# A change to a kernel

A Trainium2 kernel in raw Bass. Each change is traced through the code before it is run; then its result is given, and at the end why.

## The inputs

From the reference program:

~~~python
kernel_name = 'mk_macaron_d1_jaxref_r8_e4ce5d'
~~~

The reference program's inputs, by name, type and shape:

~~~text
L0_attn_x: float32 [2, 512, 256]
L0_attn_ln1_g: float32 [256]
L0_attn_ln1_b: float32 [256]
L0_attn_ln2_g: float32 [256]
L0_attn_ln2_b: float32 [256]
L0_attn_tm_decay: float32 [256]
L0_attn_tm_first: float32 [256]
L0_attn_tm_mk: float32 [1, 1, 256]
L0_attn_tm_mv: float32 [1, 1, 256]
L0_attn_tm_mr: float32 [1, 1, 256]
L0_attn_Wk: float32 [256, 256]
L0_attn_Wv: float32 [256, 256]
L0_attn_Wr: float32 [256, 256]
L0_attn_Wo: float32 [256, 256]
L0_attn_cm_mk: float32 [1, 1, 256]
L0_attn_cm_mr: float32 [1, 1, 256]
L0_attn_Wkey: float32 [1024, 256]
L0_attn_Wval: float32 [256, 1024]
L0_attn_Wcr: float32 [256, 256]
L0_ffn_router_w: float32 [8, 256]
L0_ffn_shared_gate: float32 [176, 256]
L0_ffn_shared_up: float32 [176, 256]
L0_ffn_shared_down: float32 [256, 176]
L0_ffn_w_gate: float32 [8, 176, 256]
L0_ffn_w_up: float32 [8, 176, 256]
L0_ffn_w_down: float32 [8, 256, 176]
~~~

## The kernel

This version passes the check below. Parts that the changes do not touch are left out, as marked.

~~~python
from contextlib import ExitStack
import concourse.bass as bass
import numpy as np
from concourse import mybir
B, S, H = 2, 512, 256
E, I, TOPK = 8, 176, 2
FF = 4 * H
P = 128
T = S // P
KH = H // P
EC = E * I // P
SC = 2
SR = I // SC
CC = EC + SC
MC = FF // P
GW = 104
ROUTER_AT = 96
LN_OF_PASS = [0, 1, 6, 7]
LN_OF_MIX = [2, 4]
LN_OF_CHAN = [3, 5]
BLOCK_OF_LN = [0, 1, 0, 0, 1, 1, 0, 1]
EPS = 1e-5
# ... lines 23 to 30 left out
def ring_steps():
    def experts(j, lo, hi):
        return [("expert", j, c) for c in range(lo, hi)]
    def shared(j, s):
        return [("shared", j, s)]
    def mix(w, b):
        return [(w, b, 0)]
    def key(b, lo, hi):
# ... lines 39 to 46 stand in the diff
            + experts(3, 0, 6) + shared(3, 1) + experts(3, 6, EC))
RING = ring_steps()
STEP = {step: n for n, step in enumerate(RING)}
ACT_READS = {"shared": 1, "expert": 1, "r": 2, "k": 0, "v": 0, "key": 2}
DVE_READS = {"shared": 1, "expert": 1, "r": 0, "k": 2, "v": 2, "key": 2}
def act_reads(n):
    return sum(ACT_READS[kind] + (kind == "shared" and i == 0) for kind, _, i in RING[:n + 1])
def dve_reads(n):
    return sum(DVE_READS[kind] for kind, _, _ in RING[:n + 1])
def macaron_kernel(nc, x_d, expert_gu_d, expert_down_d, shared_gu_d, shared_down_d,
                   rkv_d, wo_d, cr_d, key_d, val_d, vec_d, ident_d, tie_d, out_d):
# ... lines 58 to 60 left out
    with ctx:
        def sb(name, shape, dt=f32):
            return ctx.enter_context(nc.sbuf_tensor(name, shape, dt))
        def sem(name):
            return ctx.enter_context(nc.semaphore(name))
        expert_gu = sb("expert_gu", [P, EC, 2, KH, P], bf16)
        expert_down = sb("expert_down", [P, EC, H], bf16)
# ... lines 68 to 76 left out
        vec = sb("vec", [P, NVEC, KH])
        first_rel = sb("first_rel", [P, KH])
# ... lines 79 to 85 stand in the diff
        normed = sb("normed", [P, B, T, H])
        stats = sb("stats", [P, 8, T, 6])
# ... lines 88 to 93 stand in the diff
        hT = sb("hT", [P, KH, S + 1])
        delta = sb("delta", [P, KH, S])
        mixed = sb("mixed", [P, 3, KH, S])
        key_in = sb("key_in", [P, KH, S])
        cr_in = sb("cr_in", [P, KH, S])
        logitsT = sb("logitsT", [P, S])
        row_max = sb("row_max", [P, B, T])
        shifted = sb("shifted", [P, B, T, E])
        sig_neg = sb("sig_neg", [P, B, T, E])
        weight = sb("weight", [P, B, T, E])
        row_sum = sb("row_sum", [P, B, T])
        row_inv = sb("row_inv", [P, B, T])
# ... lines 106 to 108 left out
        comb = sb("comb", [P, T, E, 32], bf16)
        combT = sb("combT", [P, 2, S], bf16)
        sig_bf = sb("sig_bf", [P, 2, S], bf16)
        inner = sb("inner", [P, EC, S], bf16)
        shared_inner = sb("shared_inner", [SR, B, SC, S])
        ww_rel = sb("ww_rel", [P, KH, S])
        e2 = sb("e2", [P, KH, S])
        e2_inv = sb("e2_inv", [P, KH, S])
        sig_r = sb("sig_r", [P, KH, S])
        sig_cr = sb("sig_cr", [P, T, H])
        silu = sb("silu", [P, MC, S])
        key_stage = mixed[:, 0:2, :, :].rearrange("p a k s -> p (a k s)")
        shared_gu = sig_r[:].rearrange("p k s -> p (k s)")[:, 0:SC * 2 * KH * GW]
        comb_all = silu[:].rearrange("p m s -> p (m s)").bitcast(bf16)[:, 0:EC * S].rearrange("p (c s) -> p c s", s=S)
        sig_f = cr_in[0:SR]
        sig_key = inner[:, EC - 4:EC, :].rearrange("p c s -> p (c s)").bitcast(f32).rearrange("p (n s) -> p n s", s=S)
        rwkv = ww_rel
        bank = [ctx.enter_context(nc.psum_tensor(f"bank{n}", [P, S], f32)) for n in range(8)]
        OUT, TR = 4, 6
        def ring_bank(n, side):
            return bank[2 * side + n % 2]
        def tok(n, t):
# ... lines 131 to 137 stand in the diff
        GROUPS = [(0, 2), (2, 5), (5, 8), (8, 11)]
        gu_loaded = [sem(f"gu_loaded{n}") for n in range(len(GROUPS))]
# ... lines 140 to 146 left out
        consts_ready = sem("consts_ready")
        shared_lo_ready = sem("shared_lo_ready")
        bn_done = sem("bn_done")
# ... lines 150 to 164 stand in the diff
        key_in_ready = sem("key_in_ready")
        cr_in_ready = sem("cr_in_ready")
        key_in_lo_ready = sem("key_in_lo_ready")
        rwkv_ready = sem("rwkv_ready")
# ... lines 169 to 174 stand in the diff
        hT_copied = sem("hT_copied")
        exp_ready = sem("exp_ready")
        combT_ready = sem("combT_ready")
        act_read_ring = sem("act_read_ring")
        e2_ready = sem("e2_ready")
        key_in_hi_ready = sem("key_in_hi_ready")
# ... lines 181 to 186 stand in the diff
        key_w_lo_ready = sem("key_w_lo_ready")
        gain_ready = sem("gain_ready")
# ... lines 189 to 194 left out
        wo_made = sem("wo_made")
        cr_made = sem("cr_made")
# ... lines 197 to 209 stand in the diff
            sp.dma_start(key_stage, key_d).then_inc(key_loaded, 16)
            sp.dma_start(rkv_w[:, :, :, :], rkv_d).then_inc(rkv_loaded, 16)
            sp.dma_start(wo_w[:, :, :], wo_d).then_inc(wo_loaded, 16)
            sp.dma_start(cr_w[:, :, :], cr_d).then_inc(cr_loaded, 16)
            sp.dma_start(val_w[:, :, :], val_d).then_inc(val_loaded, 16)
            for b in range(B):
                for q in range(2):
                    sp.wait_ge(ffn_done, 2 * (2 + b) + q + 1)
                    sp.dma_start(out_d[b].rearrange("(t p) h -> p t h", p=P)[:, 2 * q:2 * q + 2, :],
                                 X1[:, b, 2 * q:2 * q + 2, :]).then_inc(stored, 16)
            sp.wait_ge(stored, 16 * 2 * B)
        @block.gpsimd
# ... lines 222 to 235 stand in the diff
                    pool.wait_ge(x12_ready, B)
                for c in range(lo, hi):
                    if j > 0:
                        pool.wait_ge(inner_ready, (j - 1) * EC + c + 1)
                    low, rows, high = expert_rows(c)
                    def row(e):
                        return combT[32 * (e % 4):32 * (e % 4) + 1, e // 4, :]
                    if high is not None:
                        g.partition_broadcast(comb_all[:, c, :], row(high)).then_inc(bcast_first, 1)
                        firsts[0] += 1
                        pool.wait_ge(bcast_first, firsts[0])
                        g.partition_broadcast(comb_all[0:rows, c, :], row(low),
                                              channels=rows).then_inc(bcast_ready, 1)
                    else:
                        g.partition_broadcast(comb_all[:, c, :], row(low)).then_inc(bcast_ready, 1)
                    pool.wait_ge(bcast_ready, j * EC + c + 1)
            def split_key_weights():
                pool.wait_ge(key_loaded, 16)
                kh, kl = (w[:, :, :].rearrange("p k m -> p (k m)") for w in (key_hi, key_lo))
                for n in range(4):
                    cols = slice(n * S, (n + 1) * S)
                    g.tensor_scalar(kh[:, cols], key_stage[:, cols], 1.0, None, ALU.mult).then_inc(key_w_hi_ready, 1)
                for n in range(4):
                    cols = slice(n * S, (n + 1) * S)
                    pool.wait_ge(key_w_hi_ready, n + 1)
                    g.tensor_tensor(kl[:, cols], key_stage[:, cols], kh[:, cols].bitcast(f32),
                                    ALU.subtract).then_inc(key_w_lo_ready, 1)
            def r_over_b(b):
                for k in range(KH):
                    pool.wait_ge(e2_ready, 4 * b + 2 * k + 2)
                    g.tensor_tensor(e2_inv[:, k, :], e2_inv[:, k, :], sig_r[:, k, :], ALU.mult).then_inc(gain_ready, 1)
# ... lines 267 to 273 stand in the diff
                if n == 0:
                    pool.wait_ge(half_ready, 1)
# ... lines 276 to 286 stand in the diff
            add_x1(0)
            r_over_b(1)
            inv_std(5)
            inv_std(6)
            add_x1(1)
# ... lines 292 to 297 stand in the diff
            a = nc.scalar.activation
            def filled(n, side):
                act.wait_ge(ring_filled, 2 * n + side + 1)
            def copy_actT(j):
                for k in range(KH):
                    act.wait_ge(transposed, KH * LN_OF_PASS[j] + k + 1)
                    a(actT_bf[:, j % 2, k, :], bank[TR + k][:, :], ACT.Copy).then_inc(actT_bf_ready, 1)
                for k in range(KH):
                    a(actT_hi[:, j % 2, k, :], bank[TR + k][:, :], ACT.Copy).then_inc(actT_copied, 1)
            def copy_hT(i, gain, offset):
                for k in range(KH):
                    act.wait_ge(transposed, KH * (i + 2) + k + 1)
                    if i in (1, 3):
                        act.wait_ge(mixed_ready, 3 * (i + 1))
                    if i == 2:
# ... lines 313 to 318 stand in the diff
                a(weight[:, j % 2], shifted[:, j % 2], ACT.Sigmoid).then_inc(exp_ready, 1)
            def copy_combT(j):
                act.wait_ge(combT_made, j + 1)
                if j:
                    act.wait_ge(bcast_ready, j * EC)
                a(combT[:].rearrange("p h s -> p (h s)"), bank[TR + 1][:, :].bitcast(bf16),
                  ACT.Copy).then_inc(combT_ready, 1)
            def expert(j, c):
                n = STEP["expert", j, c]
                filled(n, 0)
                a(sig_bf[:, n % 2, :], ring_bank(n, 0)[:, :], ACT.Sigmoid).then_inc(act_read_ring, 1)
            def shared(j, s):
                n = STEP["shared", j, s]
                filled(n, 0)
                if s == 0:
                    a(logitsT[ROUTER_AT:ROUTER_AT + E, :], ring_bank(n, 0)[ROUTER_AT:ROUTER_AT + E, :],
                      ACT.Copy).then_inc(act_read_ring, 1)
                a(sig_f[:, n % 2, :], ring_bank(n, 0)[0:SR, :], ACT.Sigmoid).then_inc(act_read_ring, 1)
# ... lines 337 to 343 left out
            def k_exp(b):
                n = STEP["k", b, 0]
                for k in range(KH):
                    act.wait_ge(dve_read_ring, dve_reads(n) - KH + k + 1)
                    a(e2[:, k, :], ww_rel[:, k, :], ACT.Exp).then_inc(e2_ready, 1)
                    a(e2_inv[:, k, :], ww_rel[:, k, :], ACT.Exp, scale=-1.0).then_inc(e2_ready, 1)
            def cr_sigmoid(b):
                for q in range(2):
# ... lines 352 to 354 left out
                    a(pair_of(sig_cr, q), bank[TR + q][:, :], ACT.Sigmoid).then_inc(sig_cr_ready, 1)
# ... lines 356 to 359 left out
            def key(b, i):
                n = STEP["key", b, i]
                if (b, i) > (0, 0):
                    last = STEP[("key", b, i - 1) if i else ("key", b - 1, MC // 2 - 1)]
                    act.wait_ge(dve_read_ring, dve_reads(last))
# ... lines 365 to 370 left out
            def experts(j, lo, hi):
                for c in range(lo, hi):
                    expert(j, c)
# ... lines 374 to 403 stand in the diff
            key(0, 3)
# ... lines 405 to 415 left out
            experts(2, 0, 4)
            shared(2, 1)
            experts(2, 4, 7)
# ... lines 419 to 426 stand in the diff
            experts(3, 6, EC)
        @block.vector
        def _(dve):
# ... lines 430 to 433 left out
            def take_stats(q, src, tiles=range(T)):
                b = BLOCK_OF_LN[q]
                for t in tiles:
                    v.bn_stats(stats[:, q, t, :], src[:, b, t, :]).then_inc(bn_done, 1)
                for t in tiles:
# ... lines 439 to 462 stand in the diff
                    v.tensor_tensor(actT_lo[:, j % 2, k, :], bank[TR + k][:, :],
                                    actT_hi[:, j % 2, k, :].bitcast(f32), ALU.subtract).then_inc(actT_lo_ready, 1)
            def shift_logits(j):
                b = j % 2
                dve.wait_ge(logits_made, j + 1)
                logits = bank[TR][:, 0:T * E].rearrange("p (t e) -> p t e", e=E)
                v.tensor_reduce(row_max[:, b, :], logits, AX.X, ALU.max).then_inc(max_ready, 1)
                dve.wait_ge(max_ready, j + 1)
                v.tensor_tensor(shifted[:, b], logits, row_max[:, b, :].unsqueeze(2).broadcast_to([P, T, E]),
                                ALU.subtract).then_inc(shift_ready, 1)
            def combine_weights(j, lo, hi):
                b = j % 2
                w = weight[:, b]
                for part in range(lo, hi):
                    if part == 0:
                        dve.wait_ge(exp_ready, j + 1)
                        v.reciprocal(sig_neg[:, b], sig_neg[:, b]).then_inc(soft_step, 1)
                        continue
                    dve.wait_ge(soft_step, (PARTS - 1) * j + part)
                    if part == 1:
                        v.tensor_tensor(w, w, sig_neg[:, b], ALU.mult).then_inc(soft_step, 1)
                    if part == 2:
                        v.tensor_reduce(row_sum[:, b, :], w, AX.X, ALU.add).then_inc(soft_step, 1)
                    if part == 3:
                        v.reciprocal(row_inv[:, b, :], row_sum[:, b, :]).then_inc(soft_step, 1)
                    if part == 4:
                        v.tensor_tensor(w, w, row_inv[:, b, :].unsqueeze(2).broadcast_to([P, T, E]),
                                        ALU.mult).then_inc(soft_step, 1)
                    if part == 5:
                        v.tensor_tensor(pair[:, :, :, :], w.unsqueeze(2).broadcast_to([P, T, E, E]),
                                        w.unsqueeze(3).broadcast_to([P, T, E, E]), ALU.subtract).then_inc(soft_step, 1)
                    if part == 6:
                        v.tensor_tensor(beats[:, :, :, :], pair[:, :, :, :],
                                        tie[:, :, :].unsqueeze(1).broadcast_to([P, T, E, E]),
                                        ALU.is_ge).then_inc(soft_step, 1)
                    if part == 7:
                        v.tensor_reduce(rank[:, :, :], beats[:, :, :, :], AX.X, ALU.add).then_inc(soft_step, 1)
                    if part == 8:
                        if j:
                            dve.wait_ge(combT_made, j)
                        v.scalar_tensor_tensor(comb[:, :, :, 0], rank[:, :, :], float(TOPK), w,
                                               ALU.is_lt, ALU.mult).then_inc(comb_ready, 1)
            def expert(j, c):
                n = STEP["expert", j, c]
                dve.wait_ge(act_read_ring, act_reads(n))
                filled(n, 1)
                v.tensor_tensor(inner[:, c, :], sig_bf[:, n % 2, :], ring_bank(n, 1)[:, :],
                                ALU.mult).then_inc(dve_read_ring, 1)
            def shared(j, s):
                n = STEP["shared", j, s]
                dve.wait_ge(act_read_ring, act_reads(n))
                filled(n, 1)
                v.tensor_tensor(shared_inner[:, j % 2, s, :], sig_f[:, n % 2, :], ring_bank(n, 1)[0:SR, :],
                                ALU.mult).then_inc(dve_read_ring, 1)
            def times_comb(j, lo, hi=None):
                for c in range(lo, lo + 1 if hi is None else hi):
                    dve.wait_ge(bcast_ready, j * EC + c + 1)
                    dve.wait_ge(dve_read_ring, dve_reads(STEP["expert", j, c]))
                    v.tensor_tensor(inner[:, c, :], inner[:, c, :], comb_all[:, c, :], ALU.mult).then_inc(inner_ready, 1)
# ... lines 522 to 535 stand in the diff
                    deltas[0] += 1
                    dve.wait_ge(hT_copied, deltas[0])
                    v.tensor_tensor(delta[:, k, :], hT[:, k, 1:S + 1], hT[:, k, 0:S], ALU.subtract).then_inc(delta_ready, 1)
            def mix_into(dst, m, k):
                return v.scalar_tensor_tensor(dst, delta[:, k, :], vec[:, m, k:k + 1], hT[:, k, 0:S], ALU.mult, ALU.add)
            def mix(b, w):
                if b == 0 and w == 0:
                    dve.wait_ge(key_w_lo_ready, 4)
                if b:
                    dve.wait_ge(ring_filled, 2 * STEP["rkv"[w], b - 1, 0] + 2)
                for k in range(KH):
                    dve.wait_ge(delta_ready, KH * 2 * b + k + 1)
                    mix_into(mixed[:, w, k, :], (MIX_R, MIX_K, MIX_V)[w], k).then_inc(mixed_ready, 1)
            def key_part(b):
# ... lines 550 to 552 left out
                for k in range(KH):
                    filled(n, k)
                    v.tensor_scalar(ww_rel[:, k, :], ring_bank(n, k)[:, :], first_rel[:, k:k + 1], 0.0,
                                    ALU.add, ALU.min).then_inc(dve_read_ring, 1)
            def wkv_part(b):
                n = STEP["v", b, 0]
                for k in range(KH):
                    filled(n, k)
                    dve.wait_ge(e2_ready, 4 * b + 2 * k + 1)
                    v.tensor_tensor(e2[:, k, :], e2[:, k, :], ring_bank(n, k)[:, :], ALU.mult).then_inc(dve_read_ring, 1)
                for k in range(KH):
                    dve.wait_ge(dve_read_ring, dve_reads(n) - KH + k + 1)
                    dve.wait_ge(gain_ready, KH * b + k + 1)
                    v.tensor_tensor(rwkv[:, k, :], e2[:, k, :], e2_inv[:, k, :], ALU.mult).then_inc(rwkv_ready, 1)
            def add_time_mix(b):
                for q in range(2):
                    dve.wait_ge(wo_made, 2 * b + q + 1)
                    dve.wait_ge(n2_ready, T * (b + 1))
                    v.tensor_tensor(pair_of(X2[:, b], q), bank[TR + q][:, :], pair_of(X2[:, b], q),
# ... lines 572 to 577 stand in the diff
                    mix_into(key_in[:, k, :], CMIX_K, k).then_inc(key_in_ready, 1)
# ... lines 579 to 584 left out
            def split_key_in(b):
                for k in range(KH):
                    dve.wait_ge(key_in_hi_ready, KH * b + k + 1)
                    v.tensor_tensor(actT_lo[:, b, k, :], key_in[:, k, :], actT_hi[:, b, k, :].bitcast(f32),
                                    ALU.subtract).then_inc(key_in_lo_ready, 1)
            def key_silu(b, i):
                n = STEP["key", b, i]
                for side in range(2):
# ... lines 593 to 598 left out
                    v.tensor_tensor(silu[:, m, :], sig_key[:, side, :], ring_bank(n, side)[:, :],
                                    ALU.mult).then_inc(dve_read_ring, 1)
            def finish_chan(b, q):
                dve.wait_ge(val_made, 2 * b + q + 1)
                dve.wait_ge(sig_cr_ready, 2 * b + q + 1)
                s = pair_of(sig_cr, q)
                v.tensor_tensor(s, s, bank[OUT + q][:, :], ALU.mult).then_inc(y_ready, 1)
                dve.wait_ge(y_ready, 2 * b + q + 1)
                dve.wait_ge(x12_ready, b + 1)
# ... lines 608 to 627 stand in the diff
            v.tensor_tensor(shared_gu_lo[:].rearrange("p s g k m -> p (s g k m)"), shared_gu,
                            shared_gu_hi[:].rearrange("p s g k m -> p (s g k m)").bitcast(f32),
                            ALU.subtract).then_inc(shared_lo_ready, 1)
            dve.wait_ge(consts_ready, 5)
            norm(1, X)
# ... lines 633 to 642 stand in the diff
            shared(0, 1)
            combine_weights(0, 6, PARTS)
            experts(0, 5, 7)
# ... lines 646 to 693 stand in the diff
            mix(1, 1)
            mix(1, 2)
            key_part(1)
# ... lines 697 to 703 stand in the diff
            mix_cr(1)
            mix_key(1)
# ... lines 706 to 712 stand in the diff
            key_silu(1, 2)
# ... lines 714 to 717 left out
            combine_weights(2, 0, PARTS)
            finish_chan(1, 0)
# ... lines 720 to 726 stand in the diff
            experts(2, 4, 7)
            split_actT(3)
# ... lines 729 to 740 stand in the diff
            finish_ffn(2, 1)
            experts(3, 0, 6)
            shared(3, 1)
            times_comb(3, 0, 3)
            for c in range(6, EC):
                expert(3, c)
                times_comb(3, c - 3)
            times_comb(3, 8, EC)
            finish_ffn(3, 0)
            finish_ffn(3, 1)
        @block.tensor
        def _(pe):
            mm = nc.tensor.matmul
# ... lines 754 to 759 left out
            def transpose_ln(q):
                b = BLOCK_OF_LN[q]
# ... lines 762 to 768 left out
                for k in range(KH):
                    for t in range(T):
                        if k == 0:
                            pe.wait_ge(normed_ready, T * q + t + 1)
                        last = nc.tensor.transpose(bank[TR + k][:, t * P:(t + 1) * P],
                                                   normed[:, b, t, k * P:(k + 1) * P], ident[:, :])
                    last.then_inc(transposed, 1)
            def transpose_logits(j):
# ... lines 777 to 779 left out
                for t in range(T):
                    last = nc.tensor.transpose(bank[TR][:, t * E:(t + 1) * E], logitsT[rows, t * P:(t + 1) * P],
                                               ident[rows, rows])
                last.then_inc(logits_made, 1)
            def transpose_comb(j):
                pe.wait_ge(comb_ready, j + 1)
                out = bank[TR + 1][:, :].bitcast(bf16)
                for h in range(2):
                    for t in range(T):
                        src = comb[:, t, 4 * h:4 * h + 4, :].rearrange("p e c -> p (e c)")
                        last = nc.tensor.transpose(out[:, h * S + t * P:h * S + (t + 1) * P], src, ident_bf[:, :])
                last.then_inc(combT_made, 1)
            def split_product(out, w_hi, w_lo, x_hi, x_lo):
                for k in range(KH):
                    for i, (w, x) in enumerate(((w_hi, x_hi), (w_hi, x_lo), (w_lo, x_hi))):
                        last = mm(out, w(k), x(k), start=(k == 0 and i == 0), stop=(k == KH - 1 and i == 2))
                return last
            def expert(j, c):
                n = STEP["expert", j, c]
                ring_free(n)
                if j == 0 and c in [lo for lo, _ in GROUPS]:
                    pe.wait_ge(gu_loaded[[lo for lo, _ in GROUPS].index(c)], 16)
                pe.wait_ge(actT_bf_ready, KH * (j + 1))
                for side in range(2):
                    for k in range(KH):
                        last = mm(ring_bank(n, side)[:, :], expert_gu[:, c, side, k, :], actT_bf[:, j % 2, k, :],
                                  start=(k == 0), stop=(k == KH - 1))
                    last.then_inc(ring_filled, 1)
            def shared(j, s):
                n = STEP["shared", j, s]
                ring_free(n)
                pe.wait_ge(actT_lo_ready, KH * (j + 1))
                for side in range(2):
                    rows = GW if (s, side) == (0, 0) else SR
                    split_product(ring_bank(n, side)[0:rows, :],
                                  lambda k: shared_gu_hi[:, s, side, k, 0:rows], lambda k: shared_gu_lo[:, s, side, k, 0:rows],
                                  lambda k: actT_hi[:, j % 2, k, :], lambda k: actT_lo[:, j % 2, k, :],
                                  ).then_inc(ring_filled, 1)
# ... lines 818 to 824 stand in the diff
                        pe.wait_ge(down_loaded, 16)
                        pe.wait_ge(shared_down_loaded, 16)
                    pe.wait_ge(dve_read_ring, dve_reads(STEP["shared", j, 1]))
                for t in (2 * q, 2 * q + 1):
                    cols = slice(t * P, (t + 1) * P)
                    for s in range(SC):
                        mm(tok(OUT, t), shared_inner[:, j % 2, s, cols], shared_down[:, s, :], start=(s == 0), stop=False)
                    for c in range(EC):
                        if t == 0:
                            pe.wait_ge(inner_ready, j * EC + c + 1)
                        last = mm(tok(OUT, t), inner[:, c, cols], expert_down[:, c, :], start=False, stop=(c == EC - 1))
                last.then_inc(down_made, 1)
            def rkv(w, b):
# ... lines 838 to 842 left out
                for m in range(KH):
                    for k in range(KH):
                        last = mm(ring_bank(n, m)[:, :], rkv_w[:, w, k, m * P:(m + 1) * P], mixed[:, w, k, :],
                                  start=(k == 0), stop=(k == KH - 1))
                    last.then_inc(ring_filled, 1)
            def project_out(b):
# ... lines 849 to 852 left out
                for t in range(T):
                    for k in range(KH):
                        last = mm(tok(TR, t), rwkv[:, k, t * P:(t + 1) * P], wo_w[:, k, :],
                                  start=(k == 0), stop=(k == KH - 1))
                    if t % 2:
                        last.then_inc(wo_made, 1)
            def chan_r(b):
# ... lines 860 to 863 left out
                for t in range(T):
                    for k in range(KH):
                        last = mm(tok(TR, t), cr_in[:, k, t * P:(t + 1) * P], cr_w[:, k, :],
                                  start=(k == 0), stop=(k == KH - 1))
                    if t % 2:
                        last.then_inc(cr_made, 1)
            def key(b, i):
# ... lines 871 to 875 left out
                for side in range(2):
                    ms = slice((2 * i + side) * P, (2 * i + side + 1) * P)
                    split_product(ring_bank(n, side)[:, :], lambda k: key_hi[:, k, ms], lambda k: key_lo[:, k, ms],
                                  lambda k: actT_hi[:, b, k, :], lambda k: actT_lo[:, b, k, :]).then_inc(ring_filled, 1)
            def value(b, i):
                for m in (2 * i, 2 * i + 1):
                    pe.wait_ge(dve_read_ring, dve_reads(STEP["key", b, i]) - 1 + m % 2)
# ... lines 883 to 889 stand in the diff
                        last = mm(tok(OUT, t), silu[:, m, t * P:(t + 1) * P], val_w[:, m, :],
                                  start=(m == 0 and t % 2 == 0), stop=(m == MC - 1), skip_group_check=True)
                        if m == MC - 1 and t == 1:
                            last.then_inc(val_made, 1)
                    last.then_inc(val_made if m == MC - 1 else val_step, 1)
# ... lines 895 to 901 stand in the diff
            shared(0, 0)
            expert(0, 2)
# ... lines 904 to 913 stand in the diff
            expert(0, 8)
            transpose_logits(1)
            experts(0, 9, EC)
# ... lines 917 to 935 stand in the diff
            value(0, 0)
# ... lines 937 to 979 left out
def kernel(**inputs):
# ... lines 981 to 985 left out
    down = a["ffn_w_down"].transpose(0, 2, 1).reshape(EC, P, H).transpose(1, 0, 2)
# ... lines 987 to 1016 left out
~~~

## The check

Each version is built for the chip and then run in the instruction-level simulator with its race detector on. The run must end, and the outputs must be finite and agree with the reference within bounds. A version can fail by a data race, a semaphore race, a deadlock, NaN or inf, wrong values, a read of memory that it has not written, or a refusal by the build. The simulator fills memory that was never written with NaN and refuses most reads of bytes that still belong to an earlier tile.

## Change 1, to the kernel above

~~~diff
--- before.py
+++ after.py
@@ -39,8 +39,7 @@
         return [("key", b, i) for i in range(lo, hi)]
     return (experts(0, 0, 2) + shared(0, 0) + experts(0, 2, 5) + shared(0, 1) + experts(0, 5, 8) + shared(1, 0)
             + experts(0, 8, EC)
-            + experts(1, 0, 9) + mix("r", 0) + experts(1, 9, 10) + mix("k", 0) + experts(1, 10, EC) + mix("v", 0)
-            + shared(1, 1)
+            + experts(1, 0, 9) + shared(1, 1) + mix("r", 0) + experts(1, 9, 10) + mix("k", 0) + experts(1, 10, EC) + mix("v", 0)
             + key(0, 0, 2) + mix("r", 1) + mix("k", 1) + mix("v", 1) + key(0, 2, 4)
             + key(1, 0, 4) + shared(2, 0)
             + experts(2, 0, 4) + shared(2, 1) + experts(2, 4, 8) + shared(3, 0) + experts(2, 8, EC)
@@ -79,7 +78,7 @@
         ident = sb("ident", [P, P])
         ident_bf = sb("ident_bf", [P, P], bf16)
         tie = sb("tie", [P, E, E])
-        minus_half = sb("minus_half", [P, 2, T])
+        minus_half = sb("minus_half", [P, T])
         X = sb("X", [P, B, T, H])
         X1 = sb("X1", [P, B, T, H])
         X2 = sb("X2", [P, B, T, H])
@@ -88,6 +87,7 @@
         mv = sb("mv", [P, 8, T, 2])
         var_eps = sb("var_eps", [P, 8, 2, T])
         rstd = sb("rstd", [P, 8, 2, T])
+        offset = sb("offset", [P, B, T])
         actT_hi = sb("actT_hi", [P, B, KH, S], f32r)
         actT_lo = sb("actT_lo", [P, B, KH, S], f32r)
         actT_bf = sb("actT_bf", [P, B, KH, S], bf16)
@@ -131,7 +131,9 @@
             return bank[n + t // 2][:, (t % 2) * H:(t % 2 + 1) * H]
         def pair_of(buf, q):
             return buf[:, 2 * q:2 * q + 2, :].rearrange("p t h -> p (t h)")
-        x_loaded = [sem(f"x_loaded{b}") for b in range(B)]
+        x0_loaded = [sem(f"x0_loaded{h}") for h in range(2)]
+        x1_loaded = sem("x1_loaded")
+        ident_loaded = sem("ident_loaded")
         consts_loaded = sem("consts_loaded")
         shared_loaded = sem("shared_loaded")
         shared_down_loaded = sem("shared_down_loaded")
@@ -150,15 +152,14 @@
         aggr_done = sem("aggr_done")
         var_ready = sem("var_ready")
         normed_ready = sem("normed_ready")
-        n2_ready = sem("n2_ready")
         actT_lo_ready = sem("actT_lo_ready")
+        offset_ready = sem("offset_ready")
         max_ready = sem("max_ready")
         shift_ready = sem("shift_ready")
         soft_step = sem("soft_step")
         comb_ready = sem("comb_ready")
         dve_read_ring = sem("dve_read_ring")
         inner_ready = sem("inner_ready")
-        ffn_sum = sem("ffn_sum")
         ffn_done = sem("ffn_done")
         delta_ready = sem("delta_ready")
         mixed_ready = sem("mixed_ready")
@@ -169,6 +170,7 @@
         x2_ready = sem("x2_ready")
         y_ready = sem("y_ready")
         chan_done = sem("chan_done")
+        n2_ready = sem("n2_ready")
         shared_hi_ready = sem("shared_hi_ready")
         actT_bf_ready = sem("actT_bf_ready")
         actT_copied = sem("actT_copied")
@@ -181,6 +183,8 @@
         sig_cr_ready = sem("sig_cr_ready")
         half_ready = sem("half_ready")
         rstd_ready = sem("rstd_ready")
+        inner_rstd_ready = sem("inner_rstd_ready")
+        half_residual_ready = sem("half_residual_ready")
         bcast_first = sem("bcast_first")
         bcast_ready = sem("bcast_ready")
         key_w_hi_ready = sem("key_w_hi_ready")
@@ -197,13 +201,15 @@
         val_step = sem("val_step")
         val_made = sem("val_made")
         block = ctx.enter_context(nc.Block())
+        def x_half(b, h):
+            return x_d[b].rearrange("(t p) h -> p t h", p=P)[:, 2 * h:2 * h + 2, :]
         @block.sync
         def _(sp):
-            for t in range(T):
-                sp.dma_start(X[:, 0, t, :], x_d[0, t * P:(t + 1) * P, :]).then_inc(x_loaded[0], 16)
-            sp.dma_start(X[:, 1, :, :], x_d[1].rearrange("(t p) h -> p t h", p=P)).then_inc(x_loaded[1], 16)
+            for h in range(2):
+                sp.dma_start(X[:, 0, 2 * h:2 * h + 2, :], x_half(0, h)).then_inc(x0_loaded[h], 16)
+            sp.dma_start(ident[:, :], ident_d).then_inc(ident_loaded, 16)
             sp.dma_start(shared_gu, shared_gu_d).then_inc(shared_loaded, 16)
-            sp.dma_start(ident[:, :], ident_d).then_inc(consts_loaded, 16)
+            sp.dma_start(X[:, 1, :, :], x_d[1].rearrange("(t p) h -> p t h", p=P)).then_inc(x1_loaded, 16)
             sp.dma_start(vec[:, :, :], vec_d).then_inc(consts_loaded, 16)
             sp.dma_start(tie[:, :, :], tie_d).then_inc(consts_loaded, 16)
             sp.dma_start(shared_down[:, :, :], shared_down_d).then_inc(shared_down_loaded, 16)
@@ -222,14 +228,24 @@
         def _(pool):
             g = nc.gpsimd
             def inv_std(q):
-                n = 2 if q in LN_OF_MIX else 1
-                pool.wait_ge(var_ready, q + 1)
-                g.tensor_tensor(rstd[:, q, 0:n, :], var_eps[:, q, 0:n, :], minus_half[:, 0:n, :],
-                                ALU.pow).then_inc(rstd_ready, 1)
+                for h in range(2):
+                    tiles = slice(2 * h, 2 * h + 2)
+                    pool.wait_ge(var_ready, 2 * q + h + 1)
+                    g.tensor_tensor(rstd[:, q, 0, tiles], var_eps[:, q, 0, tiles], minus_half[:, tiles],
+                                    ALU.pow).then_inc(rstd_ready, 1)
+                if q in LN_OF_MIX:
+                    g.tensor_tensor(rstd[:, q, 1, :], var_eps[:, q, 1, :], minus_half[:, :],
+                                    ALU.pow).then_inc(inner_rstd_ready, 1)
+            def half_residual(j):
+                b = j % 2
+                for h in range(2):
+                    pool.wait_ge(normed_ready, T * LN_OF_PASS[j] + 2 * h + 2)
+                    g.scalar_tensor_tensor(pair_of(X[:, b], h), pair_of(normed[:, b], h), 0.5, pair_of(X[:, b], h),
+                                           ALU.mult, ALU.add).then_inc(half_residual_ready, 1)
             firsts = [0]
             def broadcast_comb(j, lo, hi, norms):
                 pool.wait_ge(combT_ready, j + 1)
-                pool.wait_ge(rstd_ready, norms)
+                pool.wait_ge(rstd_ready, 2 * norms)
                 if j == 1:
                     pool.wait_ge(key_w_lo_ready, 4)
                 if j == 2:
@@ -267,7 +283,7 @@
             def add_x1(b):
                 pool.wait_ge(normed_ready, T * (LN_OF_CHAN[b] + 1))
                 g.tensor_tensor(X2[:, b], X1[:, b], X2[:, b], ALU.add).then_inc(x12_ready, 1)
-            g.memset(minus_half[:, :, :], -0.5).then_inc(half_ready, 1)
+            g.memset(minus_half[:, :], -0.5).then_inc(half_ready, 1)
             for n, (lo, hi) in enumerate(GROUPS):
                 g.dma_start(expert_gu[:, lo:hi].rearrange("p c g k m -> p (c g k m)"),
                             expert_gu_d[:, lo:hi].rearrange("p c g k m -> p (c g k m)")).then_inc(gu_loaded[n], 16)
@@ -276,11 +292,12 @@
                     inv_std(0)
             g.dma_start(expert_down[:, :, :], expert_down_d).then_inc(down_loaded, 16)
             inv_std(1)
+            half_residual(0)
+            half_residual(1)
             broadcast_comb(0, 0, EC, norms=2)
             split_key_weights()
-            broadcast_comb(1, 0, 4, norms=2)
             inv_std(2)
-            broadcast_comb(1, 4, EC, norms=3)
+            broadcast_comb(1, 0, EC, norms=3)
             r_over_b(0)
             inv_std(3)
             inv_std(4)
@@ -292,6 +309,8 @@
             broadcast_comb(2, 0, 2, norms=7)
             inv_std(7)
             broadcast_comb(2, 2, EC, norms=8)
+            half_residual(2)
+            half_residual(3)
             broadcast_comb(3, 0, EC, norms=8)
         @block.scalar
         def _(act):
@@ -313,6 +332,12 @@
                         act.wait_ge(cr_in_ready, KH)
                     a(hT[:, k, 1:S + 1], bank[TR + k][:, :], ACT.Identity, bias=vec[:, offset, k:k + 1],
                       scale=vec[:, gain, k:k + 1]).then_inc(hT_copied, 1)
+            def keep_inner_norm(q):
+                b = BLOCK_OF_LN[q]
+                act.wait_ge(offset_ready, b + 1)
+                for t in range(T):
+                    a(X2[:, b, t, :], X1[:, b, t, :], ACT.Identity, bias=offset[:, b, t:t + 1],
+                      scale=rstd[:, q, 1, t:t + 1]).then_inc(n2_ready, 1)
             def exp_logits(j):
                 act.wait_ge(shift_ready, j + 1)
                 a(sig_neg[:, j % 2], shifted[:, j % 2], ACT.Sigmoid, scale=-1.0)
@@ -374,30 +399,34 @@
             copy_actT(0)
             experts(0, 0, 2)
             shared(0, 0)
+            experts(0, 2, 4)
             exp_logits(0)
-            experts(0, 2, 5)
+            expert(0, 4)
             shared(0, 1)
+            experts(0, 5, 7)
             copy_combT(0)
-            experts(0, 5, 7)
             copy_actT(1)
             expert(0, 7)
             shared(1, 0)
+            experts(0, 8, 10)
             exp_logits(1)
-            experts(0, 8, EC)
+            expert(0, 10)
             copy_combT(1)
-            experts(1, 0, 7)
+            experts(1, 0, 5)
             copy_hT(0, G1, B1)
-            experts(1, 7, 9)
+            experts(1, 5, 9)
+            shared(1, 1)
             r_sigmoid(0)
             experts(1, 9, EC)
             k_exp(0)
-            shared(1, 1)
+            keep_inner_norm(2)
             copy_hT(1, G2, B2)
             round_key_in(0)
             cr_sigmoid(0)
             key(0, 0)
             key(0, 1)
             copy_hT(2, G1, B1)
+            keep_inner_norm(4)
             r_sigmoid(1)
             k_exp(1)
             key(0, 2)
@@ -419,8 +448,9 @@
             copy_actT(3)
             expert(2, 7)
             shared(3, 0)
+            experts(2, 8, 10)
             exp_logits(3)
-            experts(2, 8, EC)
+            expert(2, 10)
             copy_combT(3)
             experts(3, 0, 6)
             shared(3, 1)
@@ -439,24 +469,31 @@
                     dve.wait_ge(bn_done, T * q + t + 1)
                     v.bn_aggr(mv[:, q, t, :], stats[:, q, t, :]).then_inc(aggr_done, 1)
             def finish_stats(q):
-                dve.wait_ge(aggr_done, T * (q + 1))
-                var = mv[:, q, :, 1]
-                last = v.tensor_scalar(var_eps[:, q, 0, :], var, EPS, None, ALU.add)
+                for h in range(2):
+                    finish_half(q, h)
+            def finish_half(q, h):
+                tiles = slice(2 * h, 2 * h + 2)
+                dve.wait_ge(aggr_done, T * q + 2 * h + 2)
+                var = mv[:, q, tiles, 1]
                 if q in LN_OF_MIX:
-                    last = v.tensor_scalar(var_eps[:, q, 1, :], var, 1.0 + EPS, EPS * EPS, ALU.mult, ALU.add)
-                last.then_inc(var_ready, 1)
+                    v.tensor_scalar(var_eps[:, q, 1, tiles], var, EPS, None, ALU.add)
+                    v.tensor_scalar(var_eps[:, q, 0, tiles], var, 1.0 + EPS, EPS * EPS,
+                                    ALU.mult, ALU.add).then_inc(var_ready, 1)
+                else:
+                    v.tensor_scalar(var_eps[:, q, 0, tiles], var, EPS, None, ALU.add).then_inc(var_ready, 1)
+            def norm_half(q, src, h):
+                b = BLOCK_OF_LN[q]
+                dve.wait_ge(rstd_ready, 2 * q + h + 1)
+                for t in (2 * h, 2 * h + 1):
+                    v.tensor_scalar(normed[:, b, t, :], src[:, b, t, :], mv[:, q, t, 0:1], rstd[:, q, 0, t:t + 1],
+                                    ALU.subtract, ALU.mult).then_inc(normed_ready, 1)
             def norm(q, src):
-                b = BLOCK_OF_LN[q]
-                outer = 1 if q in LN_OF_MIX else 0
-                dve.wait_ge(rstd_ready, q + 1)
-                for t in range(T):
-                    v.tensor_scalar(normed[:, b, t, :], src[:, b, t, :], mv[:, q, t, 0:1], rstd[:, q, outer, t:t + 1],
-                                    ALU.subtract, ALU.mult).then_inc(normed_ready, 1)
-            def keep_inner_norm(q):
-                b = BLOCK_OF_LN[q]
-                for t in range(T):
-                    v.tensor_scalar(X2[:, b, t, :], X1[:, b, t, :], mv[:, q, t, 0:1], rstd[:, q, 0, t:t + 1],
-                                    ALU.subtract, ALU.mult).then_inc(n2_ready, 1)
+                for h in range(2):
+                    norm_half(q, src, h)
+            def inner_offset(q):
+                dve.wait_ge(inner_rstd_ready, LN_OF_MIX.index(q) + 1)
+                v.scalar_tensor_tensor(offset[:, BLOCK_OF_LN[q], :], mv[:, q, :, 0], -1.0, rstd[:, q, 1, :],
+                                       ALU.mult, ALU.mult).then_inc(offset_ready, 1)
             def split_actT(j):
                 for k in range(KH):
                     dve.wait_ge(actT_copied, KH * j + k + 1)
@@ -522,14 +559,13 @@
             def finish_ffn(j, q):
                 b = j % 2
                 dve.wait_ge(down_made, 2 * j + q + 1)
-                v.tensor_tensor(pair_of(normed[:, b], q), bank[OUT + q][:, :], pair_of(normed[:, b], q),
-                                ALU.add).then_inc(ffn_sum, 1)
-                dve.wait_ge(ffn_sum, 2 * j + q + 1)
-                v.scalar_tensor_tensor(pair_of(X1[:, b], q), pair_of(normed[:, b], q), 0.5,
+                dve.wait_ge(half_residual_ready, 2 * j + q + 1)
+                v.scalar_tensor_tensor(pair_of(X1[:, b], q), bank[OUT + q][:, :], 0.5,
                                        pair_of(X[:, b], q), ALU.mult, ALU.add).then_inc(ffn_done, 1)
-                dve.wait_ge(ffn_done, 2 * j + q + 1)
                 if j < 2:
+                    dve.wait_ge(ffn_done, 2 * j + q + 1)
                     take_stats(LN_OF_MIX[j], X1, (2 * q, 2 * q + 1))
+                    finish_half(LN_OF_MIX[j], q)
             deltas = [0]
             def take_delta():
                 for k in range(KH):
@@ -572,6 +608,7 @@
                                     ALU.add).then_inc(x2_ready, 1)
                     dve.wait_ge(x2_ready, 2 * b + q + 1)
                     take_stats(LN_OF_CHAN[b], X2, (2 * q, 2 * q + 1))
+                    finish_half(LN_OF_CHAN[b], q)
             def mix_key(b):
                 for k in range(KH):
                     dve.wait_ge(delta_ready, KH * (2 * b + 1) + k + 1)
@@ -608,20 +645,23 @@
                 v.tensor_tensor(pair_of(X[:, b], q), s, pair_of(X2[:, b], q), ALU.add).then_inc(chan_done, 1)
                 dve.wait_ge(chan_done, 2 * b + q + 1)
                 take_stats(LN_OF_PASS[2 + b], X, (2 * q, 2 * q + 1))
+                finish_half(LN_OF_PASS[2 + b], q)
             def experts(j, lo, hi):
                 for c in range(lo, hi):
                     expert(j, c)
             v.memset(comb[:].rearrange("p t e c -> p (t e c)").bitcast(mybir.dt.uint32), 0).then_inc(consts_ready, 1)
             for k in range(KH):
                 v.memset(hT[:, k, 0:1], 0.0).then_inc(consts_ready, 1)
-            dve.wait_ge(x_loaded[0], 16 * T)
-            take_stats(0, X)
-            finish_stats(0)
-            dve.wait_ge(x_loaded[1], 16)
+            for h in range(2):
+                dve.wait_ge(x0_loaded[h], 16)
+                take_stats(0, X, (2 * h, 2 * h + 1))
+                finish_half(0, h)
+            norm(0, X)
+            dve.wait_ge(x1_loaded, 16)
             take_stats(1, X)
             finish_stats(1)
-            norm(0, X)
-            dve.wait_ge(consts_loaded, 48)
+            dve.wait_ge(consts_loaded, 32)
+            dve.wait_ge(ident_loaded, 16)
             v.tensor_copy(ident_bf[:, :], ident[:, :]).then_inc(consts_ready, 1)
             v.tensor_scalar(first_rel[:, :], vec[:, FIRST, :], -NO_HISTORY, None, ALU.add).then_inc(consts_ready, 1)
             dve.wait_ge(shared_hi_ready, 1)
@@ -633,10 +673,10 @@
             split_actT(0)
             experts(0, 0, 2)
             shared(0, 0)
+            expert(0, 2)
             shift_logits(0)
-            expert(0, 2)
+            expert(0, 3)
             combine_weights(0, 0, 2)
-            expert(0, 3)
             combine_weights(0, 2, 4)
             expert(0, 4)
             combine_weights(0, 4, 6)
@@ -646,48 +686,51 @@
             split_actT(1)
             expert(0, 7)
             shared(1, 0)
-            times_comb(0, 0, 2)
+            expert(0, 8)
             shift_logits(1)
-            expert(0, 8)
+            times_comb(0, 0)
+            expert(0, 9)
+            times_comb(0, 1)
+            combine_weights(1, 0, 2)
+            expert(0, 10)
+            combine_weights(1, 2, 3)
             times_comb(0, 2)
-            combine_weights(1, 0, 1)
-            expert(0, 9)
-            combine_weights(1, 1, 3)
-            expert(0, 10)
             times_comb(0, 3, EC)
             combine_weights(1, 3, PARTS)
             finish_ffn(0, 0)
+            expert(1, 0)
+            norm_half(2, X1, 0)
             finish_ffn(0, 1)
-            finish_stats(2)
-            experts(1, 0, 3)
-            norm(2, X1)
-            experts(1, 3, 8)
+            experts(1, 1, 3)
+            norm_half(2, X1, 1)
+            inner_offset(2)
+            experts(1, 3, 6)
             take_delta()
+            expert(1, 6)
             mix(0, 0)
+            expert(1, 7)
+            mix(0, 1)
             expert(1, 8)
-            mix(0, 1)
+            shared(1, 1)
+            mix(0, 2)
+            times_comb(1, 0, 4)
             expert(1, 9)
-            mix(0, 2)
+            times_comb(1, 4, 7)
             key_part(0)
             expert(1, 10)
-            times_comb(1, 0, 5)
+            times_comb(1, 7, EC)
             wkv_part(0)
-            shared(1, 1)
-            keep_inner_norm(2)
-            times_comb(1, 5, EC)
+            finish_ffn(1, 0)
             add_time_mix(0)
-            finish_stats(3)
             norm(3, X2)
-            finish_ffn(1, 0)
+            finish_ffn(1, 1)
             take_delta()
             mix_cr(0)
             mix_key(0)
             split_key_in(0)
-            finish_ffn(1, 1)
-            finish_stats(4)
             key_silu(0, 0)
             norm(4, X1)
-            keep_inner_norm(4)
+            inner_offset(4)
             key_silu(0, 1)
             take_delta()
             mix(1, 0)
@@ -697,7 +740,6 @@
             wkv_part(1)
             key_silu(0, 2)
             add_time_mix(1)
-            finish_stats(5)
             key_silu(0, 3)
             norm(5, X2)
             take_delta()
@@ -706,7 +748,6 @@
             split_key_in(1)
             finish_chan(0, 0)
             finish_chan(0, 1)
-            finish_stats(6)
             key_silu(1, 0)
             norm(6, X)
             key_silu(1, 1)
@@ -720,7 +761,6 @@
             expert(2, 0)
             finish_chan(1, 1)
             expert(2, 1)
-            finish_stats(7)
             experts(2, 2, 4)
             norm(7, X)
             shared(2, 1)
@@ -729,12 +769,12 @@
             expert(2, 7)
             shared(3, 0)
             times_comb(2, 0, 2)
+            expert(2, 8)
             shift_logits(3)
-            expert(2, 8)
-            combine_weights(3, 0, 1)
             expert(2, 9)
-            combine_weights(3, 1, 3)
+            combine_weights(3, 0, 2)
             expert(2, 10)
+            combine_weights(3, 2, 3)
             times_comb(2, 2, EC)
             combine_weights(3, 3, PARTS)
             finish_ffn(2, 0)
@@ -818,7 +858,7 @@
             def down(j, q):
                 if q == 0:
                     if j in (1, 3):
-                        pe.wait_ge(ffn_sum, 2 * j)
+                        pe.wait_ge(ffn_done, 2 * j)
                     if j == 2:
                         pe.wait_ge(y_ready, 2 * B)
                     if j == 0:
@@ -883,7 +923,7 @@
                     if m == 0:
                         if b == 0:
                             pe.wait_ge(val_loaded, 16)
-                            pe.wait_ge(ffn_sum, 4)
+                            pe.wait_ge(ffn_done, 4)
                         else:
                             pe.wait_ge(y_ready, 2)
                     for t in range(T):
@@ -895,7 +935,11 @@
             def experts(j, lo, hi):
                 for c in range(lo, hi):
                     expert(j, c)
-            pe.wait_ge(consts_loaded, 48)
+            pe.wait_ge(consts_ready, 1)
+            zeros = comb[:].rearrange("p t e c -> p (t e c)")
+            for _ in range(10):
+                mm(bank[0][:, :], zeros[:, 0:P], zeros[:, 0:S], start=True, stop=True)
+            pe.wait_ge(ident_loaded, 16)
             transpose_ln(0)
             experts(0, 0, 2)
             pe.wait_ge(shared_lo_ready, 1)
@@ -904,10 +948,9 @@
             transpose_logits(0)
             experts(0, 3, 5)
             shared(0, 1)
-            expert(0, 5)
+            experts(0, 5, 7)
             pe.wait_ge(consts_ready, 5)
             transpose_comb(0)
-            expert(0, 6)
             transpose_ln(1)
             expert(0, 7)
             shared(1, 0)
@@ -917,19 +960,19 @@
             down(0, 0)
             transpose_comb(1)
             down(0, 1)
-            experts(1, 0, 7)
+            experts(1, 0, 5)
             transpose_ln(2)
-            experts(1, 7, 9)
+            experts(1, 5, 9)
+            shared(1, 1)
             rkv(0, 0)
             expert(1, 9)
             rkv(1, 0)
             expert(1, 10)
             rkv(2, 0)
-            shared(1, 1)
+            down(1, 0)
             project_out(0)
-            down(1, 0)
+            down(1, 1)
             transpose_ln(3)
-            down(1, 1)
             chan_r(0)
             key(0, 0)
             key(0, 1)
~~~

### Trace

1. The hunks, in order.
 - RING: `shared(1, 1)` moves between `experts(1, 0, 9)` and `mix("r", 0)`.
 - Buffers: `minus_half` becomes [P, T]; `offset` [P, B, T] is added.
 - Semaphores: the x loads and ident are split; `ffn_sum` goes; `offset_ready`, `inner_rstd_ready` and `half_residual_ready` come.
 - SP: x block 0 in two halves, ident earlier, x block 1 later.
 - Pool: `inv_std` by halves; `half_residual` on X; thresholds of `broadcast_comb` doubled; `inv_std(2)` before all of broadcast 1.
 - ACT: `keep_inner_norm` arrives; `exp_logits`, `copy_combT`, `copy_hT` and `shared(1, 1)` move.
 - DVE: `finish_half`, `norm_half`, `inner_offset`; `finish_ffn` in one instruction; schedule reordered.
 - PE: ten zero matmuls into bank 0, `ffn_done` for `ffn_sum`, schedule reordered.

2. Ring order. RING now has expert(1,8), shared(1,1), r, expert(1,9), k, expert(1,10), v. PE issues `experts(1, 5, 9)`, `shared(1, 1)`, `rkv(0, 0)`, `expert(1, 9)`, `rkv(1, 0)`, `expert(1, 10)`, `rkv(2, 0)`. ACT has `experts(1, 5, 9)`, `shared(1, 1)`, `r_sigmoid(0)`, `experts(1, 9, EC)`, `k_exp(0)`. DVE has `expert(1, 8)`, `shared(1, 1)`, `expert(1, 9)`, `key_part(0)`, `expert(1, 10)`, `wkv_part(0)`. All three agree with RING, so the cumulative ring counts match.

3. Loads. `x0_loaded[h]` receives one 16 per half, and DVE waits 16 before the statistics of that half. vec and tie give `consts_loaded` 32, and DVE waits 32. ident has its own semaphore, waited on by DVE and PE. ACT's early lines are partly left out, so any wait there is not judged.

4. Zero matmuls. Do they read unwritten bytes? `comb` is cleared by the first DVE memset, which raises `consts_ready` to 1, and PE waits for 1. `comb` holds 4*8*32 = 1024 bf16 columns, so 0:512 is inside. The next user of bank 0 is expert(0,0) on the same engine, whose `start=(k == 0)` overwrites. The later write of `comb`, part 8, comes after DVE has waited on ring fills that PE issues after these matmuls.

5. Pool residual. `half_residual(0)` waits `normed_ready` 2 then 4; `half_residual(1)` waits 6 then 8. By then DVE has read the matching X tiles in `norm`. Could `norm_half(2, X1, 0)` overwrite `normed[:, 0]` while Pool reads it? It follows `finish_ffn(0, 0)`, which waits `half_residual_ready` 1; the second half follows the wait for 2. `finish_ffn` gives 0.5*bank + (X + 0.5*normed), the old value, with only one PSUM input. No conflict there.

6. Inner norm. `var_eps[q,1]` now holds var+EPS and `var_eps[q,0]` the double-norm form. `offset` is -mean*rstd, and ACT computes X1*rstd + offset. ACT waits `offset_ready` b+1, and DVE sent that only after `inner_rstd_ready`. For q=2 the bytes of `rstd` and `offset` are written first. The parameter named `offset` in `copy_hT` shadows the buffer only inside that function.

7. The counting semaphores of the statistics carry absolute thresholds by q: `bn_done` and `aggr_done` at T*q plus a tile number, `var_ready` at 2q+h+1. They require the norms to be processed in order of q. Is that still so? The start runs q=0 and q=1, and `finish_ffn(0, 0)` and `finish_ffn(0, 1)` run q=2. Then `bn_done` = 12, `aggr_done` = 12, `var_ready` = 6.

8. The next statistics on DVE come from this new order: `wkv_part(0)`, `finish_ffn(1, 0)`, `add_time_mix(0)`, `norm(3, X2)`, `finish_ffn(1, 1)`. Before the change `add_time_mix(0)` preceded `finish_ffn(1, 0)`. `finish_ffn(1, 0)` has j=1, so `if j < 2` holds and it calls `take_stats(LN_OF_MIX[1], X1, (0, 1))` with LN_OF_MIX[1] = 4. The statistics of q=3, from `add_time_mix(0)` with LN_OF_CHAN[0] = 3, have not been issued.

9. Running `take_stats(4, X1, (0, 1))`: two `bn_stats` raise `bn_done` from 12 to 14. Then comes `dve.wait_ge(bn_done, T * q + t + 1)` with q=4, t=0: the threshold is 17. The only printed increment of `bn_done` is the `bn_stats` in `take_stats`, on DVE itself. The missing increments are those of q=3, behind this wait in the same in-order stream. Could another engine supply them? No printed Pool, ACT or PE line increments `bn_done`, and `bn_stats` appears nowhere else. DVE stays at 14 against 17 for ever.

10. Does execution reach that point? `finish_ffn(1, 0)` needs `down_made` 3. PE issues `down(1, 0)` after `rkv(2, 0)` and before `project_out(0)`, and waits `ffn_done` 2, which `finish_ffn(0, 1)` gave. The last of its `inner_ready` counts come from `times_comb(1, 7, EC)`, already issued. `half_residual_ready` 3 comes from `half_residual(1)`. `ffn_done` 3 is then sent by the instruction itself. Pool does the first half of `inv_std(2)` once `var_ready` reaches 5 and the second once it reaches 6, then all of broadcast 1, so the `bcast_ready` waits clear. The printed waits therefore lead DVE to the stuck one.

11. Secondary consequence. Even without step 9, `var_ready` 7 would come from `finish_half(4, 0)`, and Pool's `inv_std(3)`, waiting for 2*3+0+1 = 7, would read `var_eps[:, 3, 0, 0:2]` unwritten. That lies behind the DVE wait and is not reached. Later places, such as passes 2 and 3, are also behind it: `finish_chan` keeps q=6 before q=7, in order.

12. Weighing. Ring order, the residual on Pool, the zero matmuls and the inner norm close by their waits. The self-wait of DVE on `bn_done` 17 with 14 reachable is certain on every schedule. The other engines then starve: PE at `project_out(0)` and what follows, Pool at `inv_std(3)`. The forecast is a hang.

Verdict before the run: it deadlocks (chance of passing: 2 in 100).

### Result

The version was refused by the build.

~~~text
ValueError: I-92: Engine Pool is invalid for TensorScalarPtr instruction. Must be DVE. A scalar_tensor_tensor runs only on the Vector engine (DVE), and the compiler refuses the program. Use nc.vector.scalar_tensor_tensor
  line 1057, in kernel: macaron_kernel(nc, *args)
  line 227, in macaron_kernel: @block.gpsimd
  line 295, in _: half_residual(0)
  line 243, in half_residual: g.scalar_tensor_tensor(pair_of(X[:, b], h), pair_of(normed[:, b], h), 0.5, pair_of(X[:, b], h),
~~~

## Trying a fix

The build refuses `g.scalar_tensor_tensor` in `half_residual`, first called as `half_residual(0)`: the message says Pool cannot run that instruction and the Vector engine must. The change added this line, and it computes X + 0.5*normed. Pool already runs `g.tensor_scalar` and `g.tensor_tensor` elsewhere, so two such instructions with a wait between them keep the work on Pool. The half product needs space: X1's pair is free until `finish_ffn` writes it, since its older readers lie behind the `normed_ready`, `n2_ready` and `x12_ready` waits. `normed` itself cannot be halved in place without a further wait, because PE transposes it. This refusal came before any run, so the fault of steps 8 and 9 remains: `finish_ffn(1, 0)` takes q=4 statistics at `bn_done` 14 against 17. The q=3 statistics must come first, so `add_time_mix(0)` goes back ahead of it.

~~~diff
--- before.py
+++ after.py
@@ -186,4 +186,5 @@
         inner_rstd_ready = sem("inner_rstd_ready")
         half_residual_ready = sem("half_residual_ready")
+        half_normed_ready = sem("half_normed_ready")
         bcast_first = sem("bcast_first")
         bcast_ready = sem("bcast_ready")
@@ -241,6 +242,9 @@
                 for h in range(2):
                     pool.wait_ge(normed_ready, T * LN_OF_PASS[j] + 2 * h + 2)
-                    g.scalar_tensor_tensor(pair_of(X[:, b], h), pair_of(normed[:, b], h), 0.5, pair_of(X[:, b], h),
-                                           ALU.mult, ALU.add).then_inc(half_residual_ready, 1)
+                    g.tensor_scalar(pair_of(X1[:, b], h), pair_of(normed[:, b], h), 0.5, None,
+                                    ALU.mult).then_inc(half_normed_ready, 1)
+                    pool.wait_ge(half_normed_ready, 2 * j + h + 1)
+                    g.tensor_tensor(pair_of(X[:, b], h), pair_of(X[:, b], h), pair_of(X1[:, b], h),
+                                    ALU.add).then_inc(half_residual_ready, 1)
             firsts = [0]
             def broadcast_comb(j, lo, hi, norms):
@@ -721,6 +725,6 @@
             times_comb(1, 7, EC)
             wkv_part(0)
+            add_time_mix(0)
             finish_ffn(1, 0)
-            add_time_mix(0)
             norm(3, X2)
             finish_ffn(1, 1)
~~~

Both Pool instructions are kinds that the kernel already issues there, and `half_residual_ready` still counts one per half. DVE writes X1 only after that count. With q=3 first, `bn_done` goes 12, 14, 16 before q=4 starts, and PE issues `project_out(0)` without waiting for `ffn_done` 3. The new risks are one more semaphore and the early use of X1. Waits in left-out lines, tuned to the old order, are the larger doubt. Chance of passing: 77 in 100.

The patched version passed the check.

The run confirms that the build accepts the two Pool instructions and that the repaired order ends with right values; the patched version was not run on a chip. The patch cures the fault for the check. It gives up placing `finish_ffn(1, 0)` before `add_time_mix(0)`. That reorder was never run alone, so the stall rests on the recount. The forecast that `project_out(0)` does not wait for `ffn_done` 3 guessed at left-out lines.

## Why change 1 failed

The rule that decides the case comes from the message: `scalar_tensor_tensor` runs only on the Vector engine. The error is raised while the Python code creates the instruction, so no wait or semaphore count was ever run. Before the change every printed `scalar_tensor_tensor` was called through `v`, as in `mix_into` and part 8 of `combine_weights`.

On a chip. The build refuses this version, so no program exists and nothing reaches a chip.

The trace in hindsight. Step 5 went wrong. It took up the Pool residual, checked waits and overwrites, and closed with "No conflict there", never asking whether Pool may run `g.scalar_tensor_tensor`. Every earlier printed use of that instruction is `v.scalar_tensor_tensor`, and this first use on a new engine was the cue to look for an engine rule.

Steps 7 to 9 recount correctly, but the stall was not run, because the build stopped first. In the patched version `finish_ffn(1, 0)` stands after `add_time_mix(0)` and before `norm(3, X2)`, so the q=3 statistics are issued first.

Step 12 passed the residual on Pool as closed by its waits and forecast the stall, though a refusal while building precedes any stall. It also misplaces where PE would starve: `wkv_part(0)`, which sends `rwkv_ready`, stands before the stuck wait, so the first printed PE wait that cannot clear is that of `transpose_ln(3)` for `normed_ready` 4*3 + 0 + 1 = 13 with 12 reached. Some waits of `project_out` are left out.

Step 11 is loose. If the `bn_done` wait were passed, `finish_half(4, 0)` would still wait for `aggr_done` 4*4 + 0 + 2 = 18, so `var_ready` 7 would not simply follow.

To carry over. When a change issues an instruction through an engine handle that the kernel never used for it, as `g.scalar_tensor_tensor` here, check that engine's legality before its waits and counts. A build refusal comes before a deadlock that only a run would meet.
